# A change to a kernel

A Trainium2 kernel in raw Bass. Each change is traced through the code before it is run; then its result is given, and at the end why.

## The inputs

From the reference program:

~~~python
kernel_name = 'mk_lm_tower_d1_tok_ids256_r4_e03eda'
~~~

The reference program's inputs, by name, type and shape:

~~~text
x: int32 [4, 512]
mask_BSS_b0_1: bool [4, 512, 512]
fside_BSS_rel_dist: float32 [4, 512, 512]
L0_tok_atom_embed: float32 [100, 64]
L0_tok_neighbor_embed: float32 [100, 64]
L0_tok_w_rd: float32 [64]
L0_tok_w1: float32 [128, 64]
L0_tok_b1: float32 [64]
L0_tok_gamma: float32 [64]
L0_tok_beta: float32 [64]
L0_tok_w2: float32 [64, 64]
L0_tok_b2: float32 [64]
L0_attn_pos_phases: float32 [4096, 32]
L0_attn_window_deltas: float32 [5]
L0_attn_mc_w: float32 [64, 64]
L0_attn_mc_b: float32 [64]
L0_attn_hop_w1: float32 [96, 64]
L0_attn_hop_b1: float32 [64]
L0_attn_hop_w2: float32 [64, 132]
L0_attn_hop_b2: float32 [132]
L0_attn_cpe_w: float32 [64, 32]
L0_attn_cpe_b: float32 [32]
L0_attn_ve_w: float32 [64, 64]
L0_attn_ve_b: float32 [64]
L0_attn_kce_w: float32 [64, 64]
L0_attn_kce_b: float32 [64]
L0_attn_ksk_w1: float32 [128, 64]
L0_attn_ksk_b1: float32 [64]
L0_attn_ksk_w2: float32 [64, 32]
L0_attn_ksk_b2: float32 [32]
L0_attn_sg_w1: float32 [64, 32]
L0_attn_sg_b1: float32 [32]
L0_attn_sg_w2: float32 [32, 1]
L0_attn_sg_b2: float32 [1]
L0_attn_ln_g: float32 [64]
L0_attn_ln_b: float32 [64]
L0_attn_out_w: float32 [64, 64]
L0_attn_out_b: float32 [64]
L0_ffn_Wg: float32 [64, 8]
L0_ffn_bg: float32 [8]
L0_ffn_W1: float32 [8, 64, 128]
L0_ffn_b1: float32 [8, 128]
L0_ffn_W2: float32 [8, 128, 64]
L0_ffn_b2: float32 [8, 64]
~~~

## The kernel

This version passes the check below. Parts that the changes do not touch are left out, as marked.

~~~python
from contextlib import ExitStack
import numpy as np
import concourse.bass as bass
from concourse import mybir
F32 = mybir.dt.float32
F32R = mybir.dt.float32r
BF16 = mybir.dt.bfloat16
U8 = mybir.dt.uint8
I8 = mybir.dt.int8
I32 = mybir.dt.int32
ALU = mybir.AluOpType
ACT = mybir.ActivationFunctionType
AX_X = mybir.AxisListType.X
P = 128
B, L, D = 4, 512, 64
NG, NH_ = 2, 2
NC = L // P
ATOMS = 100
PH, H, W = 32, 4, 5
# ... lines 20 to 24 left out
TWO_PI = 6.283185
# ... lines 26 to 32 left out
EARLY = [("atom_T1", D + 1, ATOMS), ("neigh_T", D, ATOMS), ("w1a_b1", D + 1, D), ("w1b", D, D),
         ("w_rd", D, 1), ("part_id", P, 1), ("gamma", P, 1), ("beta", P, 1), ("w2_bd", P, P),
         ("b2_rows", P, D), ("ident", P, P), ("tri", P, P), ("half_ones", P, NH_)]
FOLD = [("pp_tok", P, NC * PH), ("deltas", P, W), ("kce_T_bd", P, P), ("ksk1c_bd", P, P), ("ksk1c_dup", D, P),
        ("kce_b", D, 1), ("ksk_b1", P, 1), ("vk_bd", P, VK), ("vk_b", P, VK), ("ln_g", P, 1), ("out_bd", P, P),
        ("ln_b", D, P), ("out_w", D, D), ("out_b", P, D)]
# ... lines 39 to 44 left out
ORDER = ("T0 T0 T0 T1 T0 T1 T0 T0 T1 T0 T1 P0 P0 T1 P0 T1 Q0 P0 T1 W0 P0 Q0 P1 Q0 Q0 P1 Q0 Q0 Q0 Q0 P1 C0 P1 "
         "P1 C0 Q1 C0 Q1 C0 C0 Q1 C0 C0 Q1 C0 C0 X0 Q1 X0 Q1 X0 C1 Q1 X0 X0 Q1 C1 X0 C1 X0 C1 X0 C1 X0 C1 X0 "
         "C1 X0 C1 X0 C1 X0 X0 X1 X0 X0 X1 X0 X0 X0 X1 X0 X0 X0 X1 X0 X0 X1 X1 X1 X1 X1 X0 X1 X1 X1 X1 X1 X1 "
         "X1 X1 X1 X1 X1 X1 X1 X1 X1 X1").split()
# ... lines 49 to 60 left out
def tower(nc, ids, dist, mask, early, folded, late, ffn, mrows, out):
# ... lines 62 to 65 left out
    with ExitStack() as ctx:
        def sb(name, shape, dt=F32):
            return ctx.enter_context(nc.sbuf_tensor(name, shape, dt))
        def sem(name):
            return ctx.enter_context(nc.semaphore(name))
        bank = [ctx.enter_context(nc.psum_tensor(f"bank{i}", [P, 512], F32)) for i in range(8)]
        early_sb = sb("early_sb", [P, early_n])
        late_sb = sb("late_sb", [P, late_n])
        ffn_sb = sb("ffn_sb", [P, ffn_n])
        fold_sb = sb("fold_sb", [P, fold_n])
        def view(tile, table):
            return {k: tile[0:r, a:b] for k, (r, a, b) in table.items()}
        K = view(early_sb, early_at) | view(late_sb, late_at) | view(ffn_sb, ffn_at) | view(fold_sb, fold_at)
        ones = sb("ones", [P, 512])
        invpos = sb("invpos", [P, L])
# ... lines 81 to 86 stand in the diff
        ksk_bias = sb("ksk_bias", [P, 1])
        outw_g = sb("outw_g", [P, P])
        row_bias = sb("row_bias", [P, D])
        NA = NC * PH + W
        ang = sb("ang", [P, NA])
        ang_n = sb("ang_n", [P, NA])
        ang_abs = sb("ang_abs", [P, NA])
# ... lines 94 to 101 left out
        onehot = sb("onehot", [ATOMS, B * L])
        neigh = sb("neigh", [P, B, NC, D])
        dist_sb = sb("dist_sb", [P, B, NC, L])
        mask_in = sb("mask_in", [P, B, NC, L // 4], I32)
        mask_sb = mask_in[:, :, :, :].bitcast(U8)
        sq = sb("sq", [P, 8, D + 1])
        sq_c = sb("sq_c", [P, L])
# ... lines 109 to 115 stand in the diff
        rs_u = sb("rs_u", [P, 40])
        rs_q = sb("rs_q", [P, 40])
        rs_w = sb("rs_w", [P, 40])
        st_c = sb("st_c", [P, 8])
        rs_y = sb("rs_y", [P, 40])
        proj = sb("proj", [P, 5, L])
        x_t, cx, hop_g, ksk_g, sg_g = [proj[0:n, i] for i, n in enumerate((P, P, P, P, 2 * SGH))]
        vk = sb("vk", [P, NG, NC, VK])
        vk_flat = vk[:, 1].rearrange("p c k -> p (c k)")
        f_t, hn = vk_flat[:, 0:L], vk_flat[:, L:2 * L].rearrange("p (c f d) -> p c f d", f=NH_, d=D)
        kph = sb("kph", [P, NG, 2, 8, PH])
        kph_abs = sb("kph_abs", [P, 2, 8, PH])
        zg = sb("zg", [P, NG, 40])
        tg = sb("tg", [P, NG, 40])
        gate = sb("gate", [P, NG, 8])
        gsum = sb("gsum", [P, NG, 8])
# ... lines 132 to 136 left out
        gcr = sb("gcr", [P, NG, 8])
# ... lines 138 to 146 left out
        feat = sb("feat", [P, NG, 2, 8, P])
        dist_flat = dist_sb[:, :, :, :].rearrange("p b c l -> p (b c l)")
        q_t = dist_flat[:, 0:1024].rearrange("p (c f i) -> p c f i", f=NH_, i=P)
        k_t = dist_flat[:, 1024:2048].rearrange("p (c f i) -> p c f i", f=NH_, i=P)
        s_m = dist_flat[:, 2048:3072].rearrange("p (a k f i) -> p a k f i", a=2, k=2, i=P)
        state = dist_flat[:, 3072:3072 + 3 * P].rearrange("p (c d) -> p c d", d=P)
        comb = dist_flat[:, 3584:4096].rearrange("p (c f d) -> p c f d", f=NH_, d=D)
        cc_t = dist_flat[:, 4608:5120]
        t_c = dist_flat[:, 5120:7168].rearrange("p (g t q) -> p g t q", g=NG, t=8)
        th = dist_flat[:, 7168:8192].rearrange("p (t q) -> p t q", t=8)
        h3 = sb("h3", [P, NG, NC, NH_, D])
        xhl = sb("xhl", [P, 8, D + P], F32R)
        x2 = hc
        x2_t = sb("x2_t", [P, L])
        xp1 = [sb(f"xp1_{g}", [P, 8 * P], F32R) for g in range(NG)]
        xp2 = [sb(f"xp2_{g}", [P, 8 * P], F32R) for g in range(NG)]
# ... lines 163 to 165 left out
        best = sb("best", [P, 8])
        mask_flat = mask_in[:, :, :, :].rearrange("p b c l -> p (b c l)").bitcast(F32)
        rest_in = mask_flat[:, 0:1024]
        picked = slice(MASK_AT, MASK_AT + MASK_ROWS)
        hid = sb("hid", [P, HB, 512])
        y_t = proj[:, 3:5]
        early_in, ids_in, fold_in, late_in, ffn_in = [sem(n + "_in") for n in ("early", "ids", "fold", "late", "ffn")]
# ... lines 173 to 188 stand in the diff
        turn_bank = (6, 4)
        block = ctx.enter_context(nc.Block())
        def v8(t):
            return t.rearrange("p c f d -> p (c f) d")
        def bc(t, n):
            return t.unsqueeze(2).broadcast_to([P, t.shape[1], n])
        def bc_rows(t, n):
            return t.unsqueeze(2).broadcast_to([t.shape[0], t.shape[1], n])
        def rows_bc(t, n):
            return t.unsqueeze(1).broadcast_to([P, n, t.shape[1]])
        def b3(i):
            return bank[i][:, :].rearrange("p (t d) -> p t d", d=D)
        def pair(t, c):
            return t[:, c, :, :].rearrange("p f d -> p (f d)")
# ... lines 203 to 207 left out
        def _(sp):
# ... lines 209 to 220 left out
            sp.wait_ge(S["dist_masked"], 2 * B)
            sp.dma_start(rest_in, mrows).then_inc(ffn_in, 16)
            for g in range(NG):
                for k in range(2):
                    sp.wait_ge(S["y_set"], 2 * g + k + 1)
                    for f in range(NH_):
# ... lines 227 to 230 left out
        def _(pool):
            nc.gpsimd.iota(invpos[:, :], [[1, L]], base=1, channel_multiplier=0,
                           allow_small_or_imprecise_dtypes=True).then_inc(S["pos_set"], 1)
            nc.gpsimd.memset(ones[:, :], 1.0).then_inc(S["ones_set"], 1)
            nc.gpsimd.memset(half_pi[:, :], PI / 2).then_inc(S["ones_set"], 1)
            nc.gpsimd.memset(sq[:, :, D:D + 1], EPS).then_inc(S["ones_set"], 1)
            one = xhl[:, :, 2 * D:2 * D + MASK_ROWS].bitcast(F32)
            nc.gpsimd.memset(one[:, :, 0:1], 1.0).then_inc(S["ones_set"], 1)
            nc.gpsimd.memset(one[:, :, 1:], 0.0).then_inc(S["ones_set"], 1)
            flags = xhl[:, :, 2 * D + MASK_ROWS:].bitcast(F32)
            nc.gpsimd.memset(flags[:, :, 2 * E:2 * E + 1], 1.0).then_inc(S["ones_set"], 1)
            nc.gpsimd.memset(flags[:, :, 2 * E + 1:], 0.0).then_inc(S["ones_set"], 1)
            def token(g):
                for f in range(NH_):
                    b = 2 * g + f
                    pool.wait_ge(dist_in[b], 32)
                    for c in range(NC):
                        diag = mask_sb[:, b, c, c * P:(c + 1) * P].bitcast(I8)
                        nc.gpsimd.affine_select(out=diag, in_=diag, compare_op=ALU.not_equal, fill=0.0, base=0,
                                                pattern=[[-1, P]], channel_multiplier=1).then_inc(S["diag_off"], 1)
# ... lines 251 to 255 left out
                if g == 0:
                    pool.wait_ge(S["trig_set"], 2)
                    for n in range(NG):
                        for f in range(NH_):
                            for k, trig in ((0, ang_cos), (1, ang_sin)):
                                dst = feat[:, n, 1, :, k * PH:(k + 1) * PH].rearrange("p (c f) q -> p c f q", f=2)[:, :, f]
                                nc.gpsimd.tensor_copy(dst, trig[:, 0:NC * PH].rearrange("p (c q) -> p c q", q=PH)
                                                      ).then_inc(S["kang_set"], 1)
                yield
            def project(g):
                yield
                pool.wait_ge(S["fused_set"], 1)
                pool.wait_ge(S["x_set"], g + 1)
                pool.wait_ge(S["xt_mm"], g + 1)
                nc.gpsimd.tensor_tensor(v8(x[:, g]), v8(h[:, g]), v8(x[:, g]), ALU.add).then_inc(pool_step, 1)
                pool.wait_ge(pool_step, g + 1)
                nc.gpsimd.tensor_tensor(v8(x[:, g]), v8(x[:, g]), rows_bc(row_bias[:, :], 8),
                                        ALU.add).then_inc(S["hx_set"], 1)
# ... lines 274 to 290 left out
        def _(act):
            def token(g):
                if g:
                    yield
                act.wait_ge(S["neigh_mm"], g + 1)
                nc.scalar.copy(neigh[:, 2 * g:2 * g + 2].rearrange("p b c d -> p (b c) d"),
                               b3(5 if g == 0 else 7)).then_inc(S["neigh_set"], 1)
# ... lines 298 to 300 left out
                act.wait_ge(S["h1_mm"], g + 1)
                if g:
                    act.wait_ge(S["h1t_mm"], g)
                nc.scalar.copy(h1_t[:, :], bank[4][:, :]).then_inc(S["h1_copied"], 1)
                yield
                act.wait_ge(S["h1t_mm"], g + 1)
                if g:
                    act.wait_ge(S["x_set"], g)
                nc.scalar.activation(sq[:, :, 0:D], b3(6), ACT.Square, scale=D ** -0.5).then_inc(S["h1_sq"], 1)
                yield
                act.wait_ge(S["hn_mm"], g + 1)
                if g:
                    act.wait_ge(S["h2_mm"], g)
# ... lines 314 to 321 stand in the diff
                    act.wait_ge(S["trig_abs"], 1)
                    nc.scalar.activation(ang_sin[:, :], ang[:, :], ACT.Sin).then_inc(S["trig_set"], 1)
                    nc.scalar.activation(ang_cos[:, :], ang_abs[:, :], ACT.Sin, bias=half_pi[:, :],
                                         scale=-1.0).then_inc(S["trig_set"], 1)
                yield
            def project(g):
# ... lines 328 to 349 left out
                nc.scalar.activation(tg[:, g], zg[:, g], ACT.Tanh, scale=0.5).then_inc(S["tg_set"], 1)
# ... lines 351 to 362 left out
            def queries(g):
# ... lines 364 to 368 left out
                for k in range(2):
                    for n, src, bias, scale in ((3, kph[:, g, k], None, TWO_PI / 2), (2, kph_abs[:, k], half_pi, -TWO_PI / 2)):
                        ins = nc.scalar.activation(feat[:, g, k, :, n * PH:(n + 1) * PH], src, ACT.Sin, scale=scale,
# ... lines 372 to 377 left out
                for k in range(2):
# ... lines 379 to 381 left out
                    nc.scalar.activation(q_sc[:, 1, 4 * k:4 * k + 4], th[:, 4 * k:4 * k + 4], ACT.Sin,
                                         scale=TWO_PI / 2).then_inc(S["sin_set"], 1)
                    act.wait_ge(S["tha_set"], 2 * g + k + 1)
                    nc.scalar.activation(q_sc[:, 0, 4 * k:4 * k + 4], thn[:, 4 * k:4 * k + 4], ACT.Sin,
                                         bias=half_pi[:, :], scale=-TWO_PI / 2).then_inc(S["cos_set"], 1)
# ... lines 387 to 389 left out
            def chunks(g):
# ... lines 391 to 400 left out
                                   bank[6 + k][:, :]).then_inc(S["qtr_set"], 1)
                yield
                yield
                yield
                yield
                yield
# ... lines 407 to 413 stand in the diff
                yield
                yield
            def weights(g):
                act.wait_ge(ffn_in, 32)
                nc.scalar.copy(eb2[picked, 0:D], K["e_b2"][picked, :]).then_inc(S["b2_hi"], 1)
                nc.scalar.copy(w1lo[:, :], rest_in).then_inc(S["w1_hi"], 1)
# ... lines 420 to 427 stand in the diff
                yield
                for k in range(2):
                    act.wait_ge(S["xp1_mm"], 2 * g + k + 1)
                    nc.scalar.copy(xp1[g][:, 512 * k:512 * k + 512], bank[x_bank[g] + k][:, :]).then_inc(S["xp1_set"], 1)
                yield
                yield
                for k in range(2):
                    act.wait_ge(S["xp2_mm"], 2 * g + k + 1)
                    nc.scalar.copy(xp2[g][:, 512 * k:512 * k + 512], bank[x_bank[g] + k][:, :]).then_inc(S["xp2_set"], 1)
                yield
                def copy_y(k):
                    act.wait_ge(S["y_mm"], 8 * g + 4 * k + 4)
                    if g:
                        act.wait_ge(S["yt_mm"], k + 1)
                    nc.scalar.copy(y_t[:, k], bank[2][:, :]).then_inc(S["y_copied"], 1)
                for n in range(19):
                    if n == 10:
                        copy_y(0)
                    if n < 16:
                        at = 16 * g + n
                        act.wait_ge(S["hid_mm"], at + 1)
                        if at >= HB:
                            act.wait_ge(S["y_mm"], (at - HB) // 2 + 1)
                        nc.scalar.activation(hid[:, at % HB], bank[hid_bank[at % 3]][:, :], ACT.Gelu).then_inc(S["hid_set"], 1)
# ... lines 452 to 456 left out
        def _(pe):
            ident = K["ident"]
# ... lines 459 to 464 left out
            def token(g):
                if g == 0:
                    pe.wait_ge(S["ids_set"], 2)
                    for n in range(B):
                        nc.tensor.matmul(bank[n][0:ATOMS, :], pick_bf[:, n * ATOMS:(n + 1) * ATOMS], ids_bf[:, :],
                                         start=True, stop=True).then_inc(S["spread_mm"], 1)
                    pe.wait_ge(S["w1_centred"], 2)
                    nc.tensor.matmul(bank[6][0:ATOMS, 0:D], K["atom_T1"], w1ac[:, :], start=True, stop=True)
                    nc.tensor.matmul(bank[6][0:ATOMS, D:2 * D], K["neigh_T"], w1bc[:, :], start=True,
                                     stop=True).then_inc(S["tables_mm"], 1)
                    pe.wait_ge(S["tables_set"], 1)
                    pe.wait_ge(S["onehot_set"], 4)
                if g:
                    yield
                for t in range(8):
                    at = (8 * g + t) * P
                    mm = nc.tensor.matmul(b3(5 if g == 0 else 7)[:, t], onehot[:, at:at + P], tables[:, D:2 * D],
                                          start=True, stop=True)
                mm.then_inc(S["neigh_mm"], 1)
                if g == 0:
                    yield
                if g:
                    pe.wait_ge(S["h1_copied"], g)
                def rows(f):
                    return bank[4][f * D:(f + 1) * D, :]
                for f in range(NH_):
# ... lines 491 to 494 left out
                pe.wait_ge(S["neigh_set"], g + 1)
                for j in range(NC):
                    for f in range(NH_):
                        b = 2 * g + f
                        if j % 2 == 0:
                            pe.wait_ge(S["dist_masked"], 2 * b + j // 2 + 1)
                        mm = nc.tensor.matmul(rows(f), neigh[:, b, j], dist_sb[:, b, j], start=False,
                                              stop=(j == NC - 1), skip_group_check=True)
                mm.then_inc(S["h1_mm"], 1)
                if g == 0:
                    fold()
                yield
                pe.wait_ge(S["h1_copied"], g + 1)
                if g:
                    pe.wait_ge(S["h1_norm"], g)
                for c in range(NC):
                    mm = nc.tensor.transpose(bank[6][:, c * P:(c + 1) * P], h1_t[:, c * P:(c + 1) * P], ident)
# ... lines 512 to 529 stand in the diff
                pe.wait_ge(late_in, 16)
                pe.wait_ge(S["x_set"], g + 1)
                if g:
                    pe.wait_ge(S["gate_read"], g)
                for c in range(NC):
                    mm = nc.tensor.transpose(bank[0][:, c * P:(c + 1) * P], pair(x[:, g], c), ident)
                mm.then_inc(S["xt_mm"], 1)
# ... lines 537 to 596 left out
            def chunks(g):
                pe.wait_ge(S["k_feat"], 2 * g + 2)
                pe.wait_ge(S["kang_set"], 8)
                if g == 0:
                    pe.wait_ge(S["h_set"], NG)
                pe.wait_ge(S["h3_set"], g) if g else pe.wait_ge(S["h1_copied"], NG)
                if g:
                    pe.wait_ge(S["var_read"], g)
                for k in range(2):
                    for t in range(4):
                        mm = nc.tensor.transpose(bank[4 + k][:, t * P:(t + 1) * P], feat[:, g, 1, 4 * k + t], ident)
                    mm.then_inc(S["ktr_mm"], 1)
                yield
                pe.wait_ge(S["q_sum"], 2 * g + 2)
# ... lines 611 to 621 stand in the diff
                    mm.then_inc(S["qtr_mm"], 1)
                yield
                def scores(c):
                    at = g * NC + c
                    pe.wait_ge(S["qtr_set"], 2 * g + c // 2 + 1)
                    pe.wait_ge(S["ktr_set"], 2 * g + 2)
                    if c:
# ... lines 629 to 634 left out
                    for f in range(NH_):
                        mm = nc.tensor.matmul(bank[5][:, f * P:(f + 1) * P], k_t[hi, c, f], q_t[hi, c, f], start=True, stop=True)
                    mm.then_inc(S["s_mm"], 1)
                def chunk_state(c):
# ... lines 639 to 642 left out
                    for f in range(NH_):
# ... lines 644 to 648 left out
                def outputs(c):
# ... lines 650 to 654 left out
                    for f in range(NH_):
                        nc.tensor.matmul(out_rows(c, f), vk[:, g, c, f * D:(f + 1) * D], s_m[:, c % 2, 0, f],
                                         start=True, stop=False, skip_group_check=True)
                    for f in range(NH_):
                        mm = nc.tensor.matmul(out_rows(c, f), values(g)[:, c, f], s_m[:, c % 2, 1, f],
                                              start=False, stop=(c == 0), skip_group_check=True)
                    if c:
                        for f in range(NH_):
# ... lines 663 to 671 left out
                    outputs(c)
                    if c < NC - 1:
                        yield
                yield
                pe.wait_ge(S["comb_sq"], g + 1)
                for c in range(NC):
                    mm = nc.tensor.matmul(bank[4][:, c * NH_:(c + 1) * NH_], sq_c[:, c * P:(c + 1) * P], K["half_ones"],
# ... lines 679 to 700 stand in the diff
                if g == 0:
                    pe.wait_ge(S["center_set"], 2 * NG)
                for c in range(NC):
                    mm = nc.tensor.matmul(bank[i + 3][:, c * 2 * E:(c + 1) * 2 * E], x2_t[:, c * P:(c + 1) * P], K["wg_bd"],
                                          start=True, stop=True)
                mm.then_inc(S["score_mm"], 1)
                yield
                pe.wait_ge(S["xhl_set"], g + 1)
                f32 = xhl[:].bitcast(F32)
                for n in range(2):
                    for t in range(4):
                        mm = nc.tensor.transpose(bank[i + n][:, t * P:(t + 1) * P], f32[:, 4 * n + t, 0:2 * D], ident)
                    mm.then_inc(S["xp1_mm"], 1)
                yield
                yield
                pe.wait_ge(S["mask_set"], g + 1)
                for n in range(2):
                    pe.wait_ge(S["xp1_set"], 2 * g + n + 1)
                    for t in range(4):
                        mm = nc.tensor.transpose(bank[i + n][:, t * P:(t + 1) * P], f32[:, 4 * n + t, D:D + P], ident)
                    mm.then_inc(S["xp2_mm"], 1)
                yield
                pe.wait_ge(S["w1_hi"], 2)
                pe.wait_ge(S["w1_lo"], 1)
                if g == 0:
                    pe.wait_ge(S["score_read"], 1)
                def hidden(n):
                    k, e = n // E, n % E
                    if n == 0:
                        pe.wait_ge(S["xp2_set"], 2 * g + 1)
                    if n == E or (n == 1 and g == 0):
                        pe.wait_ge(S["xp2_set"], 2 * g + 2)
                    if n >= 3 or g:
                        pe.wait_ge(S["hid_set"], 16 * g + n - 2)
# ... lines 735 to 737 left out
                    nc.tensor.matmul(o, w1lo[:, e * HID:(e + 1) * HID], xp2[g][:, toks], start=False,
                                     stop=True).then_inc(S["hid_mm"], 1)
                def back(n):
                    k, e = n // E, n % E
                    at = 16 * g + n
                    if e == 0:
                        if g or k:
                            pe.wait_ge(S["y_copied"], 2 * g + k)
                        pe.wait_ge(S["b2_lo"], 1)
                        nc.tensor.matmul(bank[2][:, :], eb2[picked, :], xp2[g][picked, k * 512:(k + 1) * 512],
                                         start=True, stop=False)
                    pe.wait_ge(S["hid_set"], at + 2)
                    for j in range(2):
                        mm = nc.tensor.matmul(bank[2][j * D:(j + 1) * D, :], K["e_w2"][:, (e + j) * D:(e + j + 1) * D],
                                              hid[:, (at + j) % HB], start=False, stop=(e == E - 2))
                    mm.then_inc(S["y_mm"], 1)
                def turn(k):
                    pe.wait_ge(S["y_copied"], 2 * g + k + 1)
# ... lines 756 to 761 stand in the diff
                for n in range(19):
                    if n < 16:
                        hidden(n)
                    if n >= 3 and n % 2:
                        back(n - 3)
                    if g and n == 12:
                        turn(0)
# ... lines 769 to 775 left out
        def _(dve):
            steps = [0]
            def link(ins):
                steps[0] += 1
                ins.then_inc(dve_step, 1)
                dve.wait_ge(dve_step, steps[0])
            def magnitude(dst, src):
                return nc.vector.tensor_scalar(dst.bitcast(I32), src.bitcast(I32), 0x7FFFFFFF, None, ALU.bitwise_and)
            def rsqrt(out_ap, n, source=rs_v):
# ... lines 785 to 787 left out
                link(nc.vector.tensor_tensor(u, a, v, ALU.mult))
                link(nc.vector.tensor_scalar(a, u, 0.375, -1.25, ALU.mult, ALU.add))
                link(nc.vector.tensor_tensor(a, a, u, ALU.mult))
                link(nc.vector.scalar_tensor_tensor(out=y, in0=a, scalar=1.875, in1=y, op0=ALU.add, op1=ALU.mult))
                link(nc.vector.tensor_tensor(a, y, y, ALU.mult))
                link(nc.vector.scalar_tensor_tensor(out=a, in0=a, scalar=-0.5, in1=v, op0=ALU.mult, op1=ALU.mult))
# ... lines 794 to 803 stand in the diff
                dve.wait_ge(ids_in, 16)
                nc.vector.tensor_copy(ids_bf[:, :], ids_sb).then_inc(S["ids_set"], 1)
                dve.wait_ge(early_in, 16)
                nc.vector.tensor_copy(pick_bf.rearrange("k (b a) -> k b a", b=B), bc_rows(K["ident"][0:B, 0:B], ATOMS)).then_inc(S["ids_set"], 1)
                nc.vector.tensor_reduce(w_mean[:, 0:1], K["w1a_b1"], AX_X, ALU.add)
                link(nc.vector.tensor_reduce(w_mean[0:D, 1:2], K["w1b"], AX_X, ALU.add))
                link(nc.vector.tensor_scalar(w_mean[:, 0:1], w_mean[:, 0:1], -1.0 / D, None, ALU.mult))
                link(nc.vector.tensor_scalar(w_mean[0:D, 1:2], w_mean[0:D, 1:2], -1.0 / D, None, ALU.mult))
# ... lines 812 to 817 stand in the diff
                                            K["part_id"][0:ATOMS, :], None, ALU.is_equal).then_inc(S["onehot_set"], 1)
                dve.wait_ge(S["tables_mm"], 1)
                nc.vector.tensor_copy(tables[:, :], bank[6][0:ATOMS, 0:2 * D]).then_inc(S["tables_set"], 1)
            def mask_batch(b):
                dve.wait_ge(dist_in[b], 32)
                dve.wait_ge(S["diag_off"], NC * (b + 1))
                for k in range(2):
                    rows = slice(2 * k, 2 * k + 2)
                    nc.vector.tensor_tensor(dist_sb[:, b, rows], dist_sb[:, b, rows], mask_sb[:, b, rows],
                                            ALU.mult).then_inc(S["dist_masked"], 1)
            def constants():
                dve.wait_ge(S["ones_set"], 5)
# ... lines 830 to 834 left out
                link(nc.vector.tensor_scalar(ang_n[:, :], ang_n[:, :], ROUND, None, ALU.subtract))
# ... lines 836 to 841 left out
                nc.vector.tensor_scalar(half_turn[:].rearrange("p c q -> p (c q)"), ang[:, 0:n2], 1.0 / np.pi, None, ALU.mult)
                link(nc.vector.tensor_tensor(d_exp[:, :], K["deltas"], K["deltas"], ALU.mult))
                link(nc.vector.tensor_scalar(d_exp[:, :], d_exp[:, :], -0.5, None, ALU.mult))
            def folded_weights():
                for wide in (K["vk_bd"], K["vk_b"]):
                    blocks = wide[:, 0:4 * D].rearrange("p (k d) -> p k d", d=D)
# ... lines 848 to 857 stand in the diff
                if g == 0:
                    tok_tables()
                mask_batch(2 * g)
                yield
                mask_batch(2 * g + 1)
                yield
                if g == 0:
                    constants()
                yield
                dve.wait_ge(S["h1_sq"], g + 1)
                variance(sq)
                rsqrt(st_r[:, :], 8)
                nc.vector.tensor_tensor(v8(hn[:]), b3(6), bc(st_r[:, :], D), ALU.mult).then_inc(S["h1_norm"], 1)
# ... lines 871 to 884 stand in the diff
                    folded_weights()
                dve.wait_ge(late_in, 16)
                dve.wait_ge(S["xt_set"], g + 1)
                if g:
                    dve.wait_ge(S["ksk_mm"], g)
                link(nc.vector.tensor_tensor_scan(cx[:, :], ones[:, :], x_t[:, :], 0.0, ALU.mult, ALU.add))
# ... lines 891 to 899 left out
                nc.vector.tensor_tensor(zg[:, g, 0:32].rearrange("p (t h) -> p t h", h=H),
                                        bank[1][:, 0:32].rearrange("p (t h) -> p t h", h=H), rows_bc(K["hop_b2w"], 8), ALU.add)
# ... lines 902 to 907 left out
                gate2 = gate[:, g].rearrange("p (c f) -> p c f", f=2).unsqueeze(3).broadcast_to([P, NC, NH_, D])
# ... lines 909 to 911 left out
                for k, i in ((0, 2), (1, 3)):
                    dve.wait_ge(S["center_mm"], 2 * g + k + 1)
                    nc.vector.tensor_tensor(t_c[:, g, 4 * k:4 * k + 4], bank[i][:, :].rearrange("p (t q) -> p t q", q=P),
                                            rows_bc(K["hop_b2c"], 4), ALU.add).then_inc(S["center_set"], 1)
                yield
                dve.wait_ge(S["st_mm"], g + 1)
                nc.vector.tensor_tensor(kph[:, g, 1], bank[1][:, 0:256].rearrange("p (t q) -> p t q", q=PH),
                                        rows_bc(K["ksk_b2"], 8), ALU.add).then_inc(S["st_set"], 1)
# ... lines 920 to 922 left out
            def queries(g):
# ... lines 924 to 927 left out
                nc.vector.tensor_tensor(wexp[:], wden[:, :].unsqueeze(2).broadcast_to([P, 32, W]),
                                        rows_bc(d_exp[:, :], 32), ALU.mult).then_inc(S["w_pre"], 1)
# ... lines 930 to 945 left out
                nc.vector.tensor_reduce(wden[:, :], wexp[:], AX_X, ALU.add)
                link(nc.vector.tensor_tensor(wtmp[:], wexp[:], rows_bc(ang_cos[:, NC * PH:], 32), ALU.mult))
                nc.vector.tensor_reduce(csum[:, 0], wtmp[:], AX_X, ALU.add)
                link(nc.vector.tensor_tensor(wexp[:], wexp[:], rows_bc(ang_sin[:, NC * PH:], 32), ALU.mult))
                link(nc.vector.tensor_reduce(csum[:, 1], wexp[:], AX_X, ALU.add))
# ... lines 951 to 969 left out
                nc.vector.tensor_tensor(stored_q, stored_q, bc(gcr[:, g], D), ALU.mult).then_inc(S["stored_q"], 1)
# ... lines 971 to 979 left out
                for k in range(2):
                    tiles = slice(4 * k, 4 * k + 4)
                    t3 = th[:, tiles].rearrange("p t (h q) -> p (t h) q", q=PH)
                    link(nc.vector.tensor_tensor(t3, t3, bc(phi[:, 16 * k:16 * k + 16], PH), ALU.add))
                    if g:
                        dve.wait_ge(S["cos_set"], 2 * g)
                    link(nc.vector.tensor_scalar(thn[:, tiles], th[:, tiles], 2 * ROUND, 2 * ROUND, ALU.add, ALU.subtract))
                    nc.vector.tensor_tensor(th[:, tiles], th[:, tiles], thn[:, tiles], ALU.subtract).then_inc(S["th_set"], 1)
                    dve.wait_ge(S["th_set"], 2 * g + k + 1)
                    magnitude(thn[:, tiles], th[:, tiles]).then_inc(S["tha_set"], 1)
                    yield
                dve.wait_ge(S["mag_set"], g + 1)
                for k in range(2):
                    for n, trig, done in ((1, "sin_set", "q_sin"), (0, "cos_set", "q_cos")):
                        dve.wait_ge(S[trig], 2 * g + k + 1)
                        q3 = q_sc[:, n, 4 * k:4 * k + 4].rearrange("p t (h q) -> p (t h) q", q=PH)
                        nc.vector.tensor_tensor(q3, q3, bc(mag[:, 16 * k:16 * k + 16], PH), ALU.mult).then_inc(S[done], 1)
                yield
                for k in range(2):
                    tiles = slice(4 * k, 4 * k + 4)
                    dve.wait_ge(S["q_sin"], 2 * g + k + 1)
                    dve.wait_ge(S["q_cos"], 2 * g + k + 1)
                    for n in (1, 0):
                        ins = nc.vector.tensor_tensor(q_sc[:, n, tiles, 0:2 * PH], q_sc[:, n, tiles, 0:2 * PH],
                                                      q_sc[:, n, tiles, 2 * PH:4 * PH], ALU.add)
                    link(ins)
                    for n in range(2):
                        ins = nc.vector.tensor_tensor(feat[:, g, 0, tiles, n * PH:(n + 1) * PH], q_sc[:, n, tiles, 0:PH],
                                                      q_sc[:, n, tiles, PH:2 * PH], ALU.add)
                    ins.then_inc(S["q_sum"], 1)
                yield
            def chunks(g):
# ... lines 1012 to 1034 left out
                for c in range(1, NC):
                    masked(c)
                    chunk_state(c - 1)
                    yield
                yield
                dve.wait_ge(S["var_mm"], g + 1)
                nc.vector.tensor_scalar(rs_v[:, 0:8], bank[4][:, 0:8], EPS, None, ALU.add).then_inc(S["var_read"], 1)
# ... lines 1042 to 1053 stand in the diff
                dve.wait_ge(S["w1_hi"], 1)
                nc.vector.tensor_tensor(w1lo[0:MASK_AT, :], rest_in[0:MASK_AT, :], w1lo[0:MASK_AT, :].bitcast(F32),
# ... lines 1056 to 1069 stand in the diff
                nc.vector.tensor_tensor(xhl[:, :, 0:D], v8(x2[:]), xhl[:, :, D:2 * D].bitcast(F32),
                                        ALU.subtract).then_inc(S["xhl_set"], 1)
                yield
                yield
                dve.wait_ge(S["score_mm"], g + 1)
                nc.vector.tensor_tensor(score[:], bank[x_bank[g] + 3][:, 0:64].rearrange("p (t e) -> p t e", e=E),
                                        bc(st_r[:, :], E), ALU.mult).then_inc(S["score_read"], 1)
                dve.wait_ge(S["score_read"], g + 1)
                link(nc.vector.tensor_tensor(score[:], score[:], rows_bc(K["bg"], 8), ALU.add))
                chosen = [sel, sel2]
                for k in range(2):
                    link(nc.vector.tensor_reduce(best[:, :], score[:], AX_X, ALU.max))
                    link(nc.vector.tensor_tensor(chosen[k][:], score[:], bc(best[:, :], E), ALU.is_equal))
                    link(nc.vector.tensor_tensor(chosen[k][:], chosen[k][:], rows_bc(K["tie"], 8), ALU.mult))
                    link(nc.vector.tensor_reduce(best[:, :], chosen[k][:], AX_X, ALU.max))
                    link(nc.vector.tensor_tensor(chosen[k][:], rows_bc(K["tie"], 8), bc(best[:, :], E), ALU.is_equal))
# ... lines 1086 to 1088 left out
                flags = xhl[:, :, 2 * D + MASK_ROWS:]
                link(nc.vector.tensor_tensor(flags[:, :, E:2 * E], sel[:], sel2[:], ALU.add))
                nc.vector.tensor_scalar(flags[:, :, 0:E], flags[:, :, E:2 * E].bitcast(F32), -1.0,
                                        1.0, ALU.mult, ALU.add).then_inc(S["mask_set"], 1)
                yield
                yield
                def output(k):
# ... lines 1096 to 1105 stand in the diff
                if g == 0:
                    output(0)
                output(1)
                yield
            follow({"T": token, "P": project, "Q": queries, "C": chunks, "W": weights, "X": experts})
def kernel(x, mask_BSS_b0_1, fside_BSS_rel_dist, L0_tok_atom_embed, L0_tok_neighbor_embed, L0_tok_w_rd, L0_tok_w1,
           L0_tok_b1, L0_tok_gamma, L0_tok_beta, L0_tok_w2, L0_tok_b2, L0_attn_pos_phases, L0_attn_window_deltas,
# ... lines 1113 to 1139 left out
    early = pack(EARLY, {
# ... lines 1141 to 1144 left out
        "w2_bd": bd(L0_tok_w2), "b2_rows": row(L0_tok_b2), "ident": np.eye(P, dtype=f),
        "tri": np.triu(np.ones((P, P), f)),
        "half_ones": (np.arange(P)[:, None] // D == np.arange(NH_)[None, :]).astype(f)})
    parts = {
# ... lines 1149 to 1160 left out
        "ln_g": col(L0_attn_ln_g, 2), "out_bd": bd(L0_attn_out_w), "ln_b": np.tile(col(L0_attn_ln_b), (1, P)),
        "out_w": arr(L0_attn_out_w), "out_b": row(L0_attn_out_b)}
# ... lines 1163 to 1185 left out
~~~

## The check

Each version is built for the chip and then run in the instruction-level simulator with its race detector on. The run must end, and the outputs must be finite and agree with the reference within bounds. A version can fail by a data race, a semaphore race, a deadlock, NaN or inf, wrong values, a read of memory that it has not written, or a refusal by the build. The simulator fills memory that was never written with NaN and refuses most reads of bytes that still belong to an earlier tile. The race detector takes semaphore waits and drains, with what follows from them, as order. Queue order serves between TensorE's matmuls and transposes, except in the row-tile case below; on another engine it does not order a compute instruction's write after an earlier compute instruction's read, whatever the distance. It also counts as data races, when nothing orders them, two engines on one PSUM bank and 32-partition quadrant, reads included; two matmuls from different row tiles of one tiling mode into one bank and quadrant; and two Pool instructions in which different Q7 cores both read or both write the same 16 partitions, the cores being counted from each operand's start partition. A wait on an engine's compute instruction covers its earlier compute instructions. Most reads of SBUF or PSUM bytes last written under another tensor's name are refused, padding included.

## Change 1, to the kernel above

~~~diff
--- before.py
+++ after.py
@@ -81,6 +81,13 @@
         w_mean = sb("w_mean", [D + 1, 2])
         w1ac = sb("w1ac", [D + 1, D])
         w1bc = sb("w1bc", [D, D])
+        w2c_bd = sb("w2c_bd", [P, P])
+        w2_mean = sb("w2_mean", [P, NH_])
+        b2c_rows = sb("b2c_rows", [P, D])
+        shift = sb("shift", [P, 2])
+        out_mean = sb("out_mean", [P, NH_])
+        h_mean = sb("h_mean", [P, NG, 8])
+        tok_mean = sb("tok_mean", [P, NG, 8])
         tables = sb("tables", [ATOMS, 2 * D])
         half_pi = sb("half_pi", [P, 1])
         wk_bd = sb("wk_bd", [P, P])
@@ -109,7 +116,6 @@
         h = sb("h", [P, NG, NC, NH_, D])
         hc = sb("hc", [P, NC, NH_, D])
         x = sb("x", [P, NG, NC, NH_, D])
-        st_sum = sb("st_sum", [P, 8])
         st_r = sb("st_r", [P, 8])
         rs_v = sb("rs_v", [P, 40])
         rs_a = sb("rs_a", [P, 40])
@@ -173,16 +179,16 @@
         dist_in = [sem(f"dist_in{b}") for b in range(B)]
         stored = sem("stored")
         dve_step, pool_step = sem("dve_step"), sem("pool_step")
-        names = """pos_set ones_set w1_centred tables_mm tables_set ids_set spread_mm onehot_set neigh_mm neigh_set diag_off
-            dist_masked h1_mm h1_copied h1t_mm h1_sq h1_norm hn_mm f_set h2_mm h_set x_centred x_sq x_set
+        names = """pos_set ones_set w1_centred w2_centred out_centred tables_mm tables_set ids_set spread_mm onehot_set neigh_mm neigh_set diag_off
+            dist_masked h1_mm h1_copied h1t_mm h1_sq h1_norm hn_mm f_set h2_mm h_set h_mean_set x_sq x_set
             trig_abs trig_set kang_set fold_mm fold_set fused_set
             xt_mm xt_set cx_set hop_mm hop_set sg_mm sg_set vk_mm vk_set z_mm zg_set tg_set ksk_mm ksk_set
             center_mm center_set center_tanh st_mm st_set kq_tanh st_tanh gate_set gate_mm gate_read
             w_pre w_exp at_arg at_set kph_abs_set k_feat th_set tha_set sin_set cos_set q_sum phi_set mag_set q_cos q_sin
             ktr_mm ktr_set qtr_mm qtr_set s_mm s_masked state_mm state_set out_mm comb_sq var_mm var_read values_set th_base gcr_set stored_q
-            cct_set attn_mm h3_set hx_set
-            x2_centred x2_sq x2t_mm x2t_set xhl_set xp1_mm xp1_set score_mm score_read mask_set xp2_mm xp2_set w1_hi w1_lo
-            hid_mm hid_set b2_hi b2_lo y_mm y_copied yt_mm y_set""".split()
+            cct_set attn_mm h3_set tok_mean_set hx_set
+            x2_sq x2t_mm x2t_set xhl_set xp1_mm xp1_set score_mm score_read mask_set xp2_mm xp2_set w1_hi w1_lo
+            hid_mm hid_set y_base b2_hi b2_lo y_mm y_copied yt_mm y_set""".split()
         S = {n: sem(n) for n in names}
         hid_bank = (0, 1, 3)
         x_bank = (0, 4)
@@ -314,8 +320,8 @@
                 nc.scalar.activation(f_t[:, :], bank[7][:, :], ACT.Silu, bias=K["beta"],
                                      scale=K["gamma"]).then_inc(S["f_set"], 1)
                 yield
-                act.wait_ge(S["x_centred"], g + 1)
-                nc.scalar.activation(sq[:, :, 0:D], v8(hc[:]), ACT.Square, scale=D ** -0.5).then_inc(S["x_sq"], 1)
+                act.wait_ge(S["h_set"], g + 1)
+                nc.scalar.activation(sq[:, :, 0:D], v8(h[:, g]), ACT.Square, scale=D ** -0.5).then_inc(S["x_sq"], 1)
                 yield
                 if g == 0:
                     act.wait_ge(S["ones_set"], 7)
@@ -407,7 +413,7 @@
                 act.wait_ge(S["out_mm"], NC * (g + 1))
                 if g:
                     act.wait_ge(S["var_mm"], g)
-                    act.wait_ge(S["attn_mm"], g)
+                    act.wait_ge(S["attn_mm"], 2 * g)
                 nc.scalar.activation(sq_c[:, :], bank[7][:, :], ACT.Square, scale=D ** -0.5).then_inc(S["comb_sq"], 1)
                 nc.scalar.copy(cc_t[:, :], bank[7][:, :]).then_inc(S["cct_set"], 1)
                 yield
@@ -420,8 +426,8 @@
                 nc.scalar.copy(w1hi[:, :], K["e_w1"]).then_inc(S["w1_hi"], 1)
                 yield
             def experts(g):
-                act.wait_ge(S["x2_centred"], g + 1)
-                nc.scalar.activation(sq[:, :, 0:D], v8(x2[:]), ACT.Square, scale=D ** -0.5).then_inc(S["x2_sq"], 1)
+                act.wait_ge(S["h3_set"], g + 1)
+                nc.scalar.activation(sq[:, :, 0:D], v8(h3[:, g]), ACT.Square, scale=D ** -0.5).then_inc(S["x2_sq"], 1)
                 act.wait_ge(S["x2t_mm"], g + 1)
                 nc.scalar.copy(x2_t[:, :], bank[x_bank[g]][:, :]).then_inc(S["x2t_set"], 1)
                 yield
@@ -512,18 +518,23 @@
                 mm.then_inc(S["h1t_mm"], 1)
                 yield
                 pe.wait_ge(S["h1_norm"], g + 1)
-                pe.wait_ge(S["f_set"], g) if g else pe.wait_ge(S["neigh_set"], 2)
+                pe.wait_ge(S["h_set"], g) if g else pe.wait_ge(S["neigh_set"], 2)
                 for c in range(NC):
                     mm = nc.tensor.transpose(bank[7][:, c * P:(c + 1) * P], pair(hn, c), ident)
                 mm.then_inc(S["hn_mm"], 1)
                 yield
                 pe.wait_ge(S["f_set"], g + 1)
+                pe.wait_ge(S["w2_centred"], 2)
                 if g:
                     pe.wait_ge(S["h_set"], g)
                 for c in range(NC):
-                    mm = nc.tensor.matmul(bank[5][:, c * P:(c + 1) * P], f_t[:, c * P:(c + 1) * P], K["w2_bd"],
+                    mm = nc.tensor.matmul(bank[5][:, c * P:(c + 1) * P], f_t[:, c * P:(c + 1) * P], w2c_bd[:, :],
                                           start=True, stop=True)
                 mm.then_inc(S["h2_mm"], 1)
+                for c in range(NC):
+                    mm = nc.tensor.matmul(bank[7][:, c * NH_:(c + 1) * NH_], f_t[:, c * P:(c + 1) * P], w2_mean[:, :],
+                                          start=True, stop=True)
+                mm.then_inc(S["h_mean_set"], 1)
                 yield
                 yield
             def project(g):
@@ -611,11 +622,10 @@
                 pe.wait_ge(S["stored_q"], g + 1)
                 if g:
                     pe.wait_ge(S["state_set"], 3 * g)
-                    pe.wait_ge(S["comb_sq"], g)
-                    pe.wait_ge(S["cct_set"], g)
+                    pe.wait_ge(S["tok_mean_set"], g)
                 else:
                     pe.wait_ge(S["h1_norm"], NG)
-                    pe.wait_ge(S["f_set"], NG)
+                    pe.wait_ge(S["h_set"], NG)
                 for k in range(2):
                     for t in range(4):
                         mm = nc.tensor.transpose(bank[6 + k][:, t * P:(t + 1) * P], feat[:, g, 0, 4 * k + t], ident)
@@ -679,22 +689,27 @@
                                           start=True, stop=True)
                 mm.then_inc(S["var_mm"], 1)
                 pe.wait_ge(S["cct_set"], g + 1)
+                pe.wait_ge(S["out_centred"], 2)
                 for c in range(NC):
                     mm = nc.tensor.matmul(bank[5][:, c * P:(c + 1) * P], cc_t[:, c * P:(c + 1) * P], outw_g[:, :],
                                           start=True, stop=True)
                 mm.then_inc(S["attn_mm"], 1)
+                for c in range(NC):
+                    mm = nc.tensor.matmul(bank[7][:, c * NH_:(c + 1) * NH_], cc_t[:, c * P:(c + 1) * P], out_mean[:, :],
+                                          start=True, stop=True)
+                mm.then_inc(S["attn_mm"], 1)
                 yield
                 yield
             def weights(g):
                 yield
             def experts(g):
                 i = x_bank[g]
-                pe.wait_ge(S["x2_centred"], g + 1)
+                pe.wait_ge(S["h3_set"], g + 1)
                 if g == 0:
                     pe.wait_ge(S["gate_read"], NG)
                     pe.wait_ge(S["st_set"], NG)
                 for c in range(NC):
-                    mm = nc.tensor.transpose(bank[i][:, c * P:(c + 1) * P], pair(x2, c), ident)
+                    mm = nc.tensor.transpose(bank[i][:, c * P:(c + 1) * P], pair(h3[:, g], c), ident)
                 mm.then_inc(S["x2t_mm"], 1)
                 yield
                 pe.wait_ge(S["x2t_set"], g + 1)
@@ -756,6 +771,7 @@
                     if g == 0:
                         pe.wait_ge(S["state_set"], 3 * NG)
                         pe.wait_ge(S["score_read"], NG)
+                        pe.wait_ge(S["tok_mean_set"], NG)
                     for c in range(4):
                         mm = nc.tensor.transpose(bank[turn_bank[g] + k][:, c * P:(c + 1) * P], y_t[:, k, c * P:(c + 1) * P], ident)
                     mm.then_inc(S["yt_mm"], 1)
@@ -794,10 +810,6 @@
                 link(nc.vector.scalar_tensor_tensor(out=out_ap, in0=a, scalar=1.5, in1=y, op0=ALU.add, op1=ALU.mult))
             def variance(squares):
                 link(nc.vector.tensor_reduce(rs_v[:, 0:8], squares[:, :, :], AX_X, ALU.add))
-            def centre(dst, src, done):
-                link(nc.vector.tensor_reduce(st_sum[:, :], src, AX_X, ALU.add))
-                nc.vector.scalar_tensor_tensor(out=dst, in0=bc(st_sum[:, :], D), scalar=-1.0 / D, in1=src,
-                                               op0=ALU.mult, op1=ALU.add).then_inc(S[done], 1)
             def tok_tables():
                 dve.wait_ge(S["pos_set"], 1)
                 link(nc.vector.reciprocal(invpos[:, :], invpos[:, :]))
@@ -812,6 +824,15 @@
                 nc.vector.tensor_scalar(w1ac[:, :], K["w1a_b1"], w_mean[:, 0:1], None, ALU.add).then_inc(S["w1_centred"], 1)
                 nc.vector.tensor_scalar(w1bc[:, :], K["w1b"], w_mean[0:D, 1:2], K["w_rd"], ALU.add,
                                         ALU.mult).then_inc(S["w1_centred"], 1)
+                halves = K["w2_bd"].rearrange("p (b d) -> p b d", d=D)
+                link(nc.vector.tensor_reduce(w2_mean[:, :], halves, AX_X, ALU.add))
+                link(nc.vector.tensor_scalar(w2_mean[:, :], w2_mean[:, :], 1.0 / D, None, ALU.mult))
+                nc.vector.tensor_tensor(w2c_bd[:, :].rearrange("p (b d) -> p b d", d=D), halves, bc(w2_mean[:, :], D),
+                                        ALU.subtract).then_inc(S["w2_centred"], 1)
+                link(nc.vector.tensor_reduce(shift[:, 0:1], K["b2_rows"], AX_X, ALU.add))
+                link(nc.vector.tensor_scalar(shift[:, 0:1], shift[:, 0:1], 1.0 / D, None, ALU.mult))
+                nc.vector.tensor_scalar(b2c_rows[:, :], K["b2_rows"], shift[:, 0:1], None,
+                                        ALU.subtract).then_inc(S["w2_centred"], 1)
                 for n in range(4):
                     dve.wait_ge(S["spread_mm"], n + 1)
                     nc.vector.tensor_scalar(onehot[:, n * 512:(n + 1) * 512], bank[n][0:ATOMS, :],
@@ -848,10 +869,12 @@
                     link(nc.vector.tensor_reduce(vk_mean[:, :], blocks, AX_X, ALU.add))
                     link(nc.vector.tensor_scalar(vk_mean[:, :], vk_mean[:, :], -1.0 / D, None, ALU.mult))
                     link(nc.vector.tensor_tensor(blocks, blocks, bc(vk_mean[:, :], D), ALU.add))
-                nc.vector.tensor_scalar(outw_g[:, :], K["out_bd"], K["ln_g"], None, ALU.mult)
                 dve.wait_ge(S["fold_mm"], 1)
-                nc.vector.tensor_tensor(row_bias[:, :], bank[3][:, P + 64:P + 64 + D], K["out_b"],
-                                        ALU.add).then_inc(S["fused_set"], 1)
+                link(nc.vector.tensor_tensor(row_bias[:, :], bank[3][:, P + 64:P + 64 + D], K["out_b"], ALU.add))
+                link(nc.vector.tensor_reduce(shift[:, 1:2], row_bias[:, :], AX_X, ALU.add))
+                link(nc.vector.tensor_scalar(shift[:, 1:2], shift[:, 1:2], 1.0 / D, None, ALU.mult))
+                nc.vector.tensor_scalar(row_bias[:, :], row_bias[:, :], shift[:, 1:2], None,
+                                        ALU.subtract).then_inc(S["fused_set"], 1)
                 nc.vector.tensor_tensor(ksk_bias[:, :], bank[3][:, P:P + 1], K["ksk_b1"], ALU.add)
                 nc.vector.tensor_copy(wk_bd[:, :], bank[3][:, 0:P]).then_inc(S["fold_set"], 1)
             def token(g):
@@ -871,14 +894,16 @@
                 yield
                 yield
                 dve.wait_ge(S["h2_mm"], g + 1)
-                nc.vector.tensor_tensor(v8(h[:, g]), b3(5), rows_bc(K["b2_rows"], 8), ALU.add).then_inc(S["h_set"], 1)
-                dve.wait_ge(S["h_set"], g + 1)
-                centre(v8(hc[:]), v8(h[:, g]), "x_centred")
+                if g == 0:
+                    dve.wait_ge(S["w2_centred"], 2)
+                link(nc.vector.tensor_tensor(v8(h[:, g]), b3(5), rows_bc(b2c_rows[:, :], 8), ALU.add))
+                dve.wait_ge(S["h_mean_set"], g + 1)
+                nc.vector.tensor_copy(h_mean[:, g], bank[7][:, 0:8]).then_inc(S["h_set"], 1)
                 yield
                 dve.wait_ge(S["x_sq"], g + 1)
                 variance(sq)
                 rsqrt(st_r[:, :], 8)
-                nc.vector.tensor_tensor(v8(x[:, g]), v8(hc[:]), bc(st_r[:, :], D), ALU.mult).then_inc(S["x_set"], 1)
+                nc.vector.tensor_tensor(v8(x[:, g]), v8(h[:, g]), bc(st_r[:, :], D), ALU.mult).then_inc(S["x_set"], 1)
                 yield
             def project(g):
                 if g == 0:
@@ -1042,12 +1067,23 @@
                 dve.wait_ge(S["var_read"], g + 1)
                 rsqrt(st_c[:, :], 8)
                 yield
-                dve.wait_ge(S["attn_mm"], g + 1)
+                dve.wait_ge(S["attn_mm"], 2 * g + 1)
                 link(nc.vector.tensor_tensor(v8(comb[:]), b3(5), bc(st_c[:, :], D), ALU.mult))
                 dve.wait_ge(S["hx_set"], g + 1)
                 nc.vector.tensor_tensor(v8(h3[:, g]), v8(comb[:]), v8(x[:, g]), ALU.add).then_inc(S["h3_set"], 1)
+                dve.wait_ge(S["attn_mm"], 2 * g + 2)
+                link(nc.vector.tensor_tensor(tok_mean[:, g], bank[7][:, 0:8], st_c[:, :], ALU.mult))
+                nc.vector.scalar_tensor_tensor(out=tok_mean[:, g], in0=tok_mean[:, g], scalar=shift[:, 0:1], in1=h_mean[:, g],
+                                               op0=ALU.add, op1=ALU.add).then_inc(S["tok_mean_set"], 1)
                 yield
             def weights(g):
+                link(nc.vector.tensor_scalar(outw_g[:, :], K["out_bd"], K["ln_g"], None, ALU.mult))
+                halves = outw_g[:, :].rearrange("p (b d) -> p b d", d=D)
+                link(nc.vector.tensor_reduce(out_mean[:, :], halves, AX_X, ALU.add))
+                nc.vector.tensor_scalar(out_mean[:, :], out_mean[:, :], 1.0 / D, None, ALU.mult).then_inc(S["out_centred"], 1)
+                link(nc.vector.tensor_tensor(shift[:, 0:1], shift[:, 0:1], shift[:, 1:2], ALU.add))
+                dve.wait_ge(S["out_centred"], 1)
+                nc.vector.tensor_tensor(halves, halves, bc(out_mean[:, :], D), ALU.subtract).then_inc(S["out_centred"], 1)
                 dve.wait_ge(S["b2_hi"], 1)
                 nc.vector.tensor_tensor(eb2[picked, D:2 * D], K["e_b2"][picked, :], eb2[picked, 0:D].bitcast(F32),
                                         ALU.subtract).then_inc(S["b2_lo"], 1)
@@ -1056,14 +1092,15 @@
                                         ALU.subtract).then_inc(S["w1_lo"], 1)
                 yield
             def experts(g):
-                dve.wait_ge(S["h3_set"], g + 1)
-                centre(v8(x2[:]), v8(h3[:, g]), "x2_centred")
                 yield
                 dve.wait_ge(S["x2_sq"], g + 1)
                 variance(sq)
                 rsqrt(st_r[:, :], 8)
                 dve.wait_ge(S["x2t_mm"], g + 1)
-                link(nc.vector.tensor_tensor(v8(x2[:]), v8(x2[:]), bc(st_r[:, :], D), ALU.mult))
+                dve.wait_ge(S["h3_set"], g + 1)
+                if g:
+                    dve.wait_ge(S["xp1_mm"], 2 * g)
+                link(nc.vector.tensor_tensor(v8(x2[:]), v8(h3[:, g]), bc(st_r[:, :], D), ALU.mult))
                 if g:
                     dve.wait_ge(S["xp2_mm"], 2 * g)
                 link(nc.vector.tensor_copy(xhl[:, :, D:2 * D], v8(x2[:])))
@@ -1096,10 +1133,15 @@
                     dve.wait_ge(S["yt_mm"], 2 * g + k + 1)
                     yt = bank[turn_bank[g] + k][:, :].rearrange("p (c j d) -> p j c d", j=2, d=D)
                     tiles = slice(4 * k, 4 * k + 4)
-                    link(nc.vector.tensor_tensor(v8(h[:, g])[:, tiles], yt[:, 1], v8(h3[:, g])[:, tiles], ALU.add))
+                    dve.wait_ge(S["y_base"], g + 1)
+                    link(nc.vector.tensor_tensor(v8(h[:, g])[:, tiles], yt[:, 1], v8(h[:, g])[:, tiles], ALU.add))
                     nc.vector.tensor_tensor(v8(h[:, g])[:, tiles], yt[:, 0], v8(h[:, g])[:, tiles],
                                             ALU.add).then_inc(S["y_set"], 1)
                 for n in range(-1, 18):
+                    if n == (6 if g else 16):
+                        dve.wait_ge(S["tok_mean_set"], g + 1)
+                        dve.wait_ge(S["hx_set"], g + 1)
+                        nc.vector.tensor_tensor(v8(h[:, g]), v8(h3[:, g]), bc(tok_mean[:, g], D), ALU.add).then_inc(S["y_base"], 1)
                     if g and n == 12:
                         output(0)
                     yield
~~~

### Trace

1. The hunks in order.
 - New SBUF `w2c_bd`, `w2_mean`, `b2c_rows`, `shift`, `out_mean`, `h_mean`, `tok_mean`; `st_sum` removed. Growth is under 2 KiB per partition.
 - Semaphores: `w2_centred`, `out_centred`, `h_mean_set`, `tok_mean_set`, `y_base` added; `x_centred`, `x2_centred` removed.
 - ACT token: Square reads `h[:, g]` after `h_set`. ACT chunks waits `attn_mm` at 2*g. ACT experts squares `h3` after `h3_set`.
 - PE token: `hn` transposes wait `h_set`; `h2` uses `w2c_bd`; mean matmuls go to `bank[7]` columns 0-7.
 - PE chunks: q transposes wait `tok_mean_set` or `h_set`; a second `attn_mm` group goes to `bank[7]`. PE experts transposes `h3` after `h3_set`. `turn` gains `tok_mean_set` >= NG.
 - DVE: `centre` removed; weight centring in `tok_tables`, `folded_weights`, `weights`; `h_mean` copy; `tok_mean` from `bank[7]`; `x2` from `h3`; `y_base`.

2. Algebra. Is the centred form the same function? `w2_mean` is each row's block sum over 64, so `f @ w2c_bd + b2c_rows` is the old `h` minus its mean, and `f @ w2_mean` is that mean less the `b2` mean. `x` has zero mean; `row_bias` and `outw_g` are centred, so `h3` is the centred sum. `tok_mean` = `bank7 * st_c + shift + h_mean`, with `shift[:,0:1]` holding both bias means. `y_base` adds it back. The values agree.

3. `shift[:,0:1]` is overwritten in `weights`; does an earlier reader still hold it? The reader is the `b2c_rows` subtraction, the second `w2_centred`. DVE token(0) executes `dve.wait_ge(S["w2_centred"], 2)` before W0. `shift[:,1:2]` was written under `link` in P0's first segment, ahead of W0 in ORDER. The scalar reads are therefore ordered.

4. `outw_g`: the scaling is linked, the reduce linked, `out_mean` completes at `out_centred` 1, which DVE waits for, and the in-place subtraction gives 2. PE waits for 2. Only W0 appears in ORDER, so the count is exact.

5. `f_t` gets a later reader, the mean matmuls. Can Silu of g=1 overwrite it first? ACT waits `hn_mm` 2. PE issues those transposes after the g=0 mean matmuls and after `h_set` 1, which follows `h_mean_set` 1. Closed.

6. `bank[7]` in token. The mean matmuls follow `f_set` g+1, so Silu has read the bank. DVE copies columns 0:8 after `h_mean_set`, and that copy increments `h_set`. The next printed writers are hn(1), waiting `h_set` 1, and chunks(0) q transposes, waiting `h_set` NG = 2. Project lines that might use the bank are left out; nothing is concluded from them.

7. `sq`, `st_r`, `x2`. Square for x2(1) waits `h3_set` 2, which DVE issues after the linked variance of experts(0); that orders the write. `x2` at g=1 is rewritten after `xp1_mm` 2, whose first group waited `xhl_set` 1, so the old `x2` read is finished. `y_base` waits `hx_set` and so the Pool read of `h`; `output` waits `y_base` g+1, placed at n=6 (g=1) before n=12, and at n=16 (g=0) before the trailing outputs.

8. `bank[7]` in chunks. PE waits `cct_set` g+1, so both ACT reads of the combined output are done; Square precedes the copy on ACT. Then `attn_mm` reaches 2g+1 after the `bank[5]` group and 2g+2 after the `bank[7]` group. ACT's g=1 wait of 2 covers both readers of `cc_t`. DVE emits, in this order: `h3 ... .then_inc(S["h3_set"], 1)`, then `dve.wait_ge(S["attn_mm"], 2 * g + 2)`, then `tensor_tensor(tok_mean[:, g], bank[7][:, 0:8], ...)`. The `bank[7]` read thus comes after the `h3_set` increment and is reported only by `tok_mean_set`.

9. Who writes `bank[7]` after that read? For g=0, the chunks(1) q transposes wait `tok_mean_set` 1; closed. `turn` of g=0 uses banks 6 and 7 and waits `tok_mean_set` 2; closed. For g=1 there is also experts(1): `x_bank[1]` = 4, so `bank[i + 3]` in the score matmuls is `bank[7]`. What do these wait for?

10. PE experts(1), first segment: `pe.wait_ge(S["h3_set"], g + 1)` = 2, then transposes into `bank[4]`. The additional waits there are under `if g == 0`. Second segment: `pe.wait_ge(S["x2t_set"], g + 1)` = 2, then `center_set` only under `if g == 0`, then four matmuls into `bank[7]`. `x2t_set` 2 comes from an ACT copy that waits `x2t_mm` 2, which rests on `h3_set` 2; ACT's preceding Square waits `h3_set` 2 too. The whole chain starts at the increment before the `tok_mean` read. Nothing in it requires `tok_mean_set` 2.

11. Does an earlier PE instruction supply the order, such as the wait in `turn`? Counting ORDER: 14 X0 precede the first X1, and 16 precede the second. PE experts(0) spends five segments before its loop, so the sixteenth is n=10. `turn` for g=0 is not called inside the printed part of the loop (`if g and n == 12`), and left-out lines 769-775 follow that. A g=0 `turn(0)` needs `y_copied` 1, produced by ACT at its own n=10 after `y_mm` 4, which `back(6)` at PE n=9 provides. Could it sit at n=10 or earlier in a left-out line? At n=10 the twin expression would be in those lines, unseen. But turns for g=0 are consumed by DVE `output(0)` and `output(1)` only after its loop, and nothing printed puts `turn` this early.

12. Other waits on PE in X0 n<=10: `w1_hi`, `w1_lo` and `score_read` >= 1 just ahead of the loop, `hidden` needs `xp2_set` and `hid_set` from ACT, `back` needs `hid_set` and `b2_lo`. None is a DVE event later than C1's final segment; `b2_lo` is from W0. DVE's X0 `mask_set` is far earlier. So the DVE read of `bank[7]`, columns 0:8, and the PE score write to the same bank on all four quadrants remain unordered.

13. The Trainium skill's PSUM page makes a TensorE write and a VectorE read of one bank and quadrant a collision, at any columns. Here the columns overlap as well. Formerly `bank[7]` had no DVE reader at this point, and the ACT readers were behind `comb_sq` and `cct_set`, which PE had observed before `attn_mm`.

14. Remaining places: `bank[5]` is read before `h3_set`, so experts(1) may use it. New PSUM operands are one per DVE instruction, and matmul shapes are legal. No wait cycle appears: all C0 segments precede C1, so `tok_mean_set` 1 is reachable.

15. Ranking: the unordered `bank[7]` pair in experts(1) depends on no data values and is seen by a happens-before detector on any schedule. The forecast is a data race, with a small reservation for the unseen position of the g=0 `turn`.

Verdict before the run: it fails with a data race (chance of passing: 8 in 100).

### Result

The version failed with a data race.

~~~text
PsumBankConflict: PSUM bank conflict (core 0): PE WRITE(bank7) and the earlier DVE READ(bank7) both use PSUM bank 7, partitions 0-31, and nothing orders them: the earlier instruction is DVE instruction #329 and engine PE is only synchronized with DVE instructions through #328.
Prior Instruction I-1742 : DVE TensorTensor wait:S[attn_mm]>=4 out=[dt.float32@tok_mean_set+8:[[16, 128], [1, 8]]] in=[dt.float32@bank7_set:[[512, 128], [1, 8]], dt.float32@st_c_set:[[8, 128], [1, 8]]] op=AluOpType.mult  update:S[dve_step]++1
Current Instruction I-905 :  PE Matmult wait:S[x2t_set]>=2 out=[dt.float32@bank7_set:[[512, 128], [1, 16]]] in=[dt.float32@ffn_sb_set:[[1632, 128], [1, 16]], dt.float32@x2_t_set:[[512, 128], [1, 128]]] start_tensor_calc=True stop_tensor_calc=True tile_size=(128, 128) tile_position=(0, 0) 
~~~

## Trying a fix

Step 10 found this. DVE #329 (I-1742), waiting `attn_mm` >= 4, reads `bank[7]` for `tok_mean`; PE I-905 is the experts(1) score matmul, waiting only `x2t_set` >= 2. PE's knowledge stops at #328, the `h3_set` addition. A wait on `tok_mean_set` must precede those matmuls.

~~~diff
--- before.py
+++ after.py
@@ -714,4 +714,5 @@
                 yield
                 pe.wait_ge(S["x2t_set"], g + 1)
+                pe.wait_ge(S["tok_mean_set"], g + 1)
                 if g == 0:
                     pe.wait_ge(S["center_set"], 2 * NG)
~~~

`tok_mean_set` 2 follows the `bank[7]` read on DVE, so the score matmuls now come after it. No cycle appears: DVE C1 needs only `attn_mm` 4 and `hx_set` 2, both independent of X1, and C0 serves g=0 likewise. No space is added. Later accesses, such as `y_base` and the turns, have printed waits; a fault hidden in left-out lines or past the first report is the remaining risk. Chance of passing: 86 in 100.

The patched version passed the check.

The pass confirms in the simulator that the added wait cures the race; the patched version was not run on a chip. It also adds order at g = 0, where the scores go to `bank[3]` and need none of it. The forecast's "DVE C1 needs only `attn_mm` 4 and `hx_set` 2" is false: `chunks` also has `dve.wait_ge(S["var_mm"], g + 1)`. PE's C1 supplies that before X1, so no cycle follows.

## Why change 1 failed

The check counts two engines on one PSUM bank and quadrant with no order between them as a data race, and the Trainium skill's PSUM page adds that disjoint columns of the bank collide too. Before the change no printed DVE line read `bank[7]` here; PE's waits on `comb_sq` and `cct_set` covered ACT's reads. A chip would be exposed: on overlap a collision error and mostly wrong data; if the write lands first, `tok_mean[:, 1]` comes from scores (not run).

The trace in hindsight. The forecast was right, and steps 9 and 10 decided it; both hold. Step 8's "reported only by `tok_mean_set`" is too strong: the message shows that the linked read itself increments `dve_step`, but no printed PE line waits on that. Steps 11 and 12 rested partly on left-out lines: where the g = 0 `turn`, which waits for `tok_mean_set`, is called, and where PE's loop yields. The message settles that doubt, since it finds nothing that orders PE after the read.

To carry over. When a change adds a PSUM access, such as a read after the instruction whose semaphore already releases the next stage, resolve every later bank index, such as `bank[i + 3]` for each g. Check that each later use of that bank and quadrant by another engine is ordered after the new access: by a wait on its own increment, on that of a later compute instruction of its engine (as `tok_mean_set` is here), or by what follows from other waits or drains.
